# A change to a kernel

A Trainium2 kernel in raw Bass. Each change is traced through the code before it is run; then its result is given, and at the end why.

## The inputs

From the reference program:

~~~python
kernel_name = 'mk_dlrm_tower_d1_rec_r8_59ae17'
~~~

The reference program's inputs, by name, type and shape:

~~~text
dense_ctx: float32 [1024, 16]
ids: int32 [1024, 39]
tbl_0: float32 [125000, 16]
tbl_1: float32 [1250, 16]
tbl_2: float32 [12500, 16]
tbl_3: float32 [12500, 16]
tbl_4: float32 [1250, 16]
tbl_5: float32 [1250, 16]
tbl_6: float32 [1000, 16]
tbl_7: float32 [1250, 16]
tbl_8: float32 [1250, 16]
tbl_9: float32 [1000, 16]
tbl_10: float32 [12500, 16]
tbl_11: float32 [12500, 16]
tbl_12: float32 [125000, 16]
tbl_13: float32 [12500, 16]
tbl_14: float32 [12500, 16]
tbl_15: float32 [1000, 16]
tbl_16: float32 [1000, 16]
tbl_17: float32 [1000, 16]
tbl_18: float32 [1250, 16]
tbl_19: float32 [1000, 16]
tbl_20: float32 [125000, 16]
tbl_21: float32 [12500, 16]
tbl_22: float32 [12500, 16]
tbl_23: float32 [125000, 16]
tbl_24: float32 [125000, 16]
tbl_25: float32 [125000, 16]
tbl_26: float32 [1000, 16]
tbl_27: float32 [1000, 16]
tbl_28: float32 [125000, 16]
tbl_29: float32 [125000, 16]
tbl_30: float32 [1250, 16]
tbl_31: float32 [1250, 16]
tbl_32: float32 [125000, 16]
tbl_33: float32 [12500, 16]
tbl_34: float32 [125000, 16]
tbl_35: float32 [1000, 16]
tbl_36: float32 [1000, 16]
tbl_37: float32 [125000, 16]
tbl_38: float32 [125000, 16]
W_top1: float32 [272, 512]
b_top1: float32 [512]
W_top2: float32 [512, 256]
b_top2: float32 [256]
W_top3: float32 [256, 1]
L0_rec_W0: float32 [128, 1521, 1]
L0_rec_W1: float32 [128, 4992, 1]
~~~

## The kernel

This version passes the check below.

~~~python
import numpy as np
import concourse.bass as bass
from concourse import mybir
from contextlib import ExitStack
BATCH = 1024
F = 39
D = 16
H = 128
CTX = 16
M1, M2 = 512, 256
BT = 128
TILES = BATCH // BT
CB = 32
CHUNKS = BT // CB
COLS = CB * D
GROUPS = 4
GB = CB // GROUPS // 2
FO = F + 1
SHIFTS = ((0, 1, 6, 31), (0, 2, 12, 23), (0, 3, 7, 22))
LAST_SHIFTS = (0, 13)
SOURCES = 5
PAIRS = ((0, 1), (0, 2), (1, 2), (0, 3), (1, 3), (2, 3), (0, 4))
NP = len(PAIRS)
RUNS = tuple((j, min(k for k in range(NP) if PAIRS[k][1] == j), sum(p[1] == j for p in PAIRS))
             for j in range(1, SOURCES))
SPLIT_RUNS = 3
SPLIT = 6
KEPT = 3
PARTS = 3
HALF = (0, 20, F)
def fields_of(source):
    shifts = LAST_SHIFTS if source == 4 else [s[source] for s in SHIFTS]
    return [(F * g + p, (p + s) % F) for g, s in enumerate(shifts) for p in range(F)]
def build(nc, ids, tables, ctx_t, w0_ab, w0_ba, w1, select, select_t, own, ident, w_top1z, w_top1c,
          b_top1, w_top2, b_top2, w_top3, out):
    f32, f32r, bf16, i32 = mybir.dt.float32, mybir.dt.float32r, mybir.dt.bfloat16, mybir.dt.int32
    ALU, ACT = mybir.AluOpType, mybir.ActivationFunctionType
    with ExitStack() as stack:
        def sb(name, shape, dt=f32):
            return stack.enter_context(nc.sbuf_tensor(name, shape, dt))
        def ps(name, shape, dt=f32):
            return stack.enter_context(nc.psum_tensor(name, shape, dt))
        def sem(name):
            return stack.enter_context(nc.semaphore(name))
        w0ab_sb = sb("w0ab_sb", [128, NP, H])
        w0ba_sb = sb("w0ba_sb", [128, NP, H])
        w0_sb = sb("w0_sb", [128, NP, H])
        w0_hi = sb("w0_hi", [128, SPLIT, H], f32r)
        w0_lo = sb("w0_lo", [128, SPLIT, H], f32r)
        w1_sb = sb("w1_sb", [H, F, H])
        select_sb = sb("select_sb", [PARTS * F, SOURCES, 128], bf16)
        select_t_sb = sb("select_t_sb", [PARTS * F, F], bf16)
        select_f = sb("select_f", [PARTS * F, SOURCES, 128])
        select_t_f = sb("select_t_f", [PARTS * F, F])
        own_sb = sb("own_sb", [128, GB])
        ident_sb = sb("ident_sb", [128, 128])
        ident_bf = sb("ident_bf", [128, 128], bf16)
        wt1z_sb = sb("wt1z_sb", [128, 2, M1])
        wt1c_sb = sb("wt1c_sb", [CTX, M1])
        bt1_sb = sb("bt1_sb", [128, M1 // 128])
        wt2_sb = sb("wt2_sb", [128, M1 // 128, M2])
        bt2_sb = sb("bt2_sb", [128, M2 // 128])
        wt3_sb = sb("wt3_sb", [128, M2 // 128])
        ids_sb = [sb(f"ids_sb{h}", [BT, HALF[h + 1] - HALF[h]], i32) for h in range(2)]
        rows_sb = [sb(f"rows_sb{h}", [BT, HALF[h + 1] - HALF[h], D]) for h in range(2)]
        rest_sb = [sb(f"rest_sb{h}", [BT, HALF[h + 1] - HALF[h], D]) for h in range(2)]
        parts_sb = sb("parts_sb", [BT, D, PARTS * F], bf16)
        parts_t = sb("parts_t", [PARTS * F, BT, D], bf16)
        kept = sb("kept", [128, 2, KEPT, COLS])
        prods = sb("prods", [128, SPLIT, COLS])
        prods_hi = sb("prods_hi", [128, 2, SPLIT, COLS], f32r)
        prods_lo = sb("prods_lo", [128, 2, SPLIT, COLS], f32r)
        prods_whole = sb("prods_whole", [128, 2, NP - SPLIT, COLS])
        h1_sb = sb("h1_sb", [H, 2, COLS])
        h1t_sb = sb("h1t_sb", [128, 2, GROUPS, H])
        spread = sb("spread", [128, 2, GROUPS, GB, FO])
        gram = sb("gram", [H, FO, BT])
        z_sb = sb("z_sb", [128, 2, BT])
        ctx_sb = sb("ctx_sb", [CTX, BATCH])
        m1_sb = sb("m1_sb", [128, M1 // 128, BT])
        m2_sb = sb("m2_sb", [128, M2 // 128, BT])
        y_sb = sb("y_sb", [1, BATCH])
        source_ps = [ps(f"source_ps{i}", [128, COLS]) for i in range(2)]
        h1_ps = ps("h1_ps", [H, COLS])
        h1t_ps = ps("h1t_ps", [128, GROUPS, H])
        gram_ps = ps("gram_ps", [H, 2, 512])
        x_ps = ps("x_ps", [128, 512])
        top_ps = ps("top_ps", [128, 512])
        turned_ps = [x_ps[0:PARTS * F, :].bitcast(bf16),
                     h1t_ps[0:PARTS * F, :, :].rearrange("p g h -> p (g h)").bitcast(bf16)]
        ids_loaded = [sem(f"ids_loaded{h}") for h in range(2)]
        gathered = [sem(f"gathered{h}") for h in range(2)]
        front_loaded = sem("front_loaded")
        w0_loaded = sem("w0_loaded")
        w1_loaded = sem("w1_loaded")
        top_loaded = sem("top_loaded")
        y_stored = sem("y_stored")
        w0_ready = sem("w0_ready")
        constants_set = sem("constants_set")
        first_part = [sem(f"first_part{h}") for h in range(2)]
        first_rest = [sem(f"first_rest{h}") for h in range(2)]
        second_part = [sem(f"second_part{h}") for h in range(2)]
        parts_done = sem("parts_done")
        turned = sem("turned")
        turned_copied = [sem(f"turned_copied{r}") for r in range(2)]
        selected = sem("selected")
        source_kept = sem("source_kept")
        multiplied = sem("multiplied")
        rounded = sem("rounded")
        rest_ready = sem("rest_ready")
        h1_ready = sem("h1_ready")
        h1_copied = sem("h1_copied")
        h1_turned = sem("h1_turned")
        h1t_copied = sem("h1t_copied")
        x_turned = sem("x_turned")
        x_spread = sem("x_spread")
        gram_ready = sem("gram_ready")
        gram_copied = sem("gram_copied")
        z2_ready = sem("z2_ready")
        z_copied = sem("z_copied")
        m1_ready = sem("m1_ready")
        m1_copied = sem("m1_copied")
        m2_ready = sem("m2_ready")
        m2_copied = sem("m2_copied")
        y_ready = sem("y_ready")
        top_free = sem("top_free")
        block = stack.enter_context(nc.Block())
        def over_tiles(eng, body):
            body(0, True, False)
            with eng.Fori(1, TILES - 1) as t:
                body(t, False, False)
            body(TILES - 1, False, True)
        @block.sync
        def _(sp):
            def load_ids(t, first):
                for h in range(2):
                    if not first:
                        sp.wait_ge(gathered[h], 16 * (HALF[h + 1] - HALF[h]) * t)
                    rows = ids.rearrange("(t p) f -> t p f", p=BT)[bass.ds(t, 1), :, HALF[h]:HALF[h + 1]]
                    sp.dma_start(ids_sb[h][:, :], rows.rearrange("t p f -> p (t f)"))\
                      .then_inc(ids_loaded[h], 16)
            load_ids(0, True)
            for to, of in ((select_f, select), (select_t_f, select_t), (own_sb, own)):
                sp.dma_start(to[:], of).then_inc(front_loaded, 16)
            sp.dma_start(w0ab_sb[:], w0_ab).then_inc(w0_loaded, 16)
            sp.dma_start(w0ba_sb[:], w0_ba).then_inc(w0_loaded, 16)
            sp.dma_start(w1_sb[:], w1).then_inc(w1_loaded, 16)
            for to, of in ((wt1z_sb, w_top1z), (wt1c_sb, w_top1c), (bt1_sb, b_top1), (wt2_sb, w_top2),
                           (bt2_sb, b_top2), (wt3_sb, w_top3), (ctx_sb, ctx_t)):
                sp.dma_start(to[:], of).then_inc(top_loaded, 16)
            with sp.Fori(1, TILES) as t:
                load_ids(t, False)
            sp.wait_ge(top_free, 1 + TILES)
            sp.dma_start(out.rearrange("(a b) o -> a (b o)", a=1), y_sb[:, :]).then_inc(y_stored, 16)
            sp.wait_ge(y_stored, 16)
        @block.gpsimd
        def _(pool):
            def gather(t, first):
                for h in range(2):
                    pool.wait_ge(ids_loaded[h], 16 * (t + 1))
                    if not first:
                        pool.wait_ge(first_rest[h], t)
                        pool.wait_ge(ids_loaded[h], 16)
                    for f in range(HALF[h], HALF[h + 1]):
                        n = f - HALF[h]
                        pool.indirect_dma_start(
                            rows_sb[h][:, n, :], None, tables[f],
                            bass.IndirectOffsetOnAxis(ap=ids_sb[h][:, n:n + 1], axis=0),
                        ).then_inc(gathered[h], 16)
            gather(0, True)
            with pool.Fori(1, TILES) as t:
                gather(t, False)
        def part(which, h):
            lo = which * F
            return parts_sb[:, :, lo + HALF[h]:lo + HALF[h + 1]].rearrange("p d f -> p f d")
        @block.scalar
        def _(act):
            act.dma_start(ident_sb[:, :], ident).then_inc(front_loaded, 16)
            act.wait_ge(front_loaded, 64)
            for to, of in ((ident_bf, ident_sb), (select_sb, select_f), (select_t_sb, select_t_f)):
                act.activation(to[:], of[:], ACT.Copy).then_inc(constants_set, 1)
            def split(t, first):
                for h in range(2):
                    act.wait_ge(gathered[h], 16 * (HALF[h + 1] - HALF[h]) * (t + 1))
                    if h == 0 and not first:
                        act.wait_ge(turned, 2 * t)
                    act.activation(part(0, h), rows_sb[h][:, :, :], ACT.Copy).then_inc(first_part[h], 1)
                for h in range(2):
                    act.wait_ge(first_rest[h], t + 1)
                    act.activation(part(1, h), rest_sb[h][:, :, :], ACT.Copy).then_inc(second_part[h], 1)
            def copy_turned(t):
                act.wait_ge(turned, 2 * t + 1)
                act.activation(parts_t[:, :, 0:8], turned_ps[0].rearrange("p (d b) -> p b d", d=8),
                               ACT.Copy).then_inc(turned_copied[0], 1)
            def keep(n, c, j, first):
                act.wait_ge(selected, SOURCES * n + j + 1)
                if j == 0 and not first:
                    act.wait_ge(multiplied, len(RUNS) * (n - 1))
                act.activation(kept[:, c % 2, j, :], source_ps[(SOURCES * c + j) % 2][:, :], ACT.Copy)\
                   .then_inc(source_kept, 1)
            def round_products(n, c, r, first):
                _, k, many = RUNS[r]
                act.wait_ge(multiplied, len(RUNS) * n + r + 1)
                if r == 0 and not first:
                    act.wait_ge(h1_ready, n - 1)
                act.activation(prods_hi[:, c % 2, k:k + many, :], prods[:, k:k + many, :], ACT.Copy)\
                   .then_inc(rounded, 1)
            def copy_h1(n, c, first):
                act.wait_ge(h1_ready, n + 1)
                if not first:
                    act.wait_ge(h1_turned, n - 1)
                act.activation(h1_sb[:, c % 2, :], h1_ps[:, :], ACT.Copy).then_inc(h1_copied, 1)
            def copy_gram(n, c, pair, t):
                act.wait_ge(gram_ready, 2 * n + pair + 1)
                if c == 0 and pair == 0 and not (isinstance(t, int) and t == 0):
                    act.wait_ge(z_copied, 2 * t)
                to = gram[:, :, CB * c:CB * (c + 1)].rearrange("p f (s q) -> p f s q", s=2)
                act.activation(to[:, :, :, 2 * GB * pair:2 * GB * (pair + 1)],
                               gram_ps[:, :, 0:2 * GB * FO].rearrange("p s (b f) -> p f s b", f=FO), ACT.Copy)\
                   .then_inc(gram_copied, 1)
            def copy_h1t(n, c, first):
                act.wait_ge(h1_turned, n + 1)
                if not first:
                    act.wait_ge(gram_ready, 2 * (n - 1))
                act.activation(h1t_sb[:, c % 2, :, :], h1t_ps[:, :, :], ACT.Copy).then_inc(h1t_copied, 1)
            def tile(t, first, last):
                for c in range(CHUNKS):
                    n = CHUNKS * t + c
                    before, after = (c - 1) % CHUNKS, (c + 1) % CHUNKS
                    has_before, has_after = not (first and c == 0), not (last and c == CHUNKS - 1)
                    t_before = t - 1 if c == 0 else t
                    if has_after:
                        keep(n + 1, after, 0, first and c == 0)
                        keep(n + 1, after, 1, False)
                        keep(n + 1, after, 2, False)
                        round_products(n + 1, after, 0, first and c == 0)
                    if has_before:
                        copy_h1t(n - 1, before, first and c < 3)
                    if has_after:
                        round_products(n + 1, after, 1, False)
                    if has_before:
                        copy_gram(n - 1, before, 0, t_before)
                    if has_after:
                        round_products(n + 1, after, 2, False)
                    if has_before:
                        copy_gram(n - 1, before, 1, t_before)
                    if c == CHUNKS - 2 and not last:
                        copy_turned(t + 1)
                    copy_h1(n, c, first and c < 2)
                    if c == 1 and not last:
                        split(t + 1, False)
                if last:
                    copy_h1t(n, c, False)
                    copy_gram(n, c, 0, t)
                    copy_gram(n, c, 1, t)
            split(0, True)
            copy_turned(0)
            keep(0, 0, 0, True)
            keep(0, 0, 1, True)
            round_products(0, 0, 0, True)
            keep(0, 0, 2, True)
            round_products(0, 0, 1, True)
            round_products(0, 0, 2, True)
            over_tiles(act, tile)
        @block.vector
        def _(dve):
            def split(t):
                for h in range(2):
                    dve.wait_ge(first_part[h], t + 1)
                    dve.tensor_tensor(rest_sb[h][:, :, :], rows_sb[h][:, :, :], part(0, h), ALU.subtract)\
                       .then_inc(first_rest[h], 1)
                for h in range(2):
                    dve.wait_ge(second_part[h], t + 1)
                    dve.tensor_tensor(part(2, h), rest_sb[h][:, :, :], part(1, h), ALU.subtract)\
                       .then_inc(parts_done, 1)
            def copy_turned(t):
                dve.wait_ge(turned, 2 * t + 2)
                dve.tensor_copy(parts_t[:, :, 8:16], turned_ps[1].rearrange("p (d b) -> p b d", d=8))\
                   .then_inc(turned_copied[1], 1)
            def multiply(n, c, r, first):
                j, k, many = RUNS[r]
                dve.wait_ge(selected, SOURCES * n + j + 1)
                dve.wait_ge(source_kept, KEPT * n + min(j, KEPT - 1) + 1)
                if r == 0 and not first:
                    dve.wait_ge(h1_ready, n - 1)
                if r < SPLIT_RUNS:
                    if not (isinstance(n, int) and n == 0):
                        dve.wait_ge(rest_ready, SPLIT_RUNS * (n - 1) + r + 1)
                    to = prods[:, k:k + many, :]
                else:
                    to = prods_whole[:, c % 2, k - SPLIT:k - SPLIT + many, :]
                one = source_ps[(SOURCES * c + j) % 2][:, :].rearrange("p (o x) -> p o x", o=1)
                dve.tensor_tensor(to, one.to_broadcast([128, many, COLS]), kept[:, c % 2, 0:many, :],
                                  ALU.mult).then_inc(multiplied, 1)
            def rest(n, c, r):
                _, k, many = RUNS[r]
                dve.wait_ge(rounded, SPLIT_RUNS * n + r + 1)
                dve.tensor_tensor(prods_lo[:, c % 2, k:k + many, :], prods[:, k:k + many, :],
                                  prods_hi[:, c % 2, k:k + many, :].bitcast(f32), ALU.subtract)\
                   .then_inc(rest_ready, 1)
            def spread_x(n, c, first):
                dve.wait_ge(x_turned, n + 1)
                if not first:
                    dve.wait_ge(gram_ready, 2 * (n - 1))
                x = x_ps[:, 0:GROUPS * F].rearrange("p (g o f) -> p g o f", g=GROUPS, o=1)
                mask = own_sb[:, :].rearrange("p (g b f) -> p g b f", g=1, f=1)
                dve.tensor_tensor(spread[:, c % 2, :, :, 0:F],
                                  x.to_broadcast([128, GROUPS, GB, F]),
                                  mask.to_broadcast([128, GROUPS, GB, F]), ALU.mult).then_inc(x_spread, 1)
            def copy_z(t):
                dve.wait_ge(z2_ready, t + 1)
                dve.tensor_copy(z_sb[:, 1, :], top_ps[:, 0:BT]).then_inc(z_copied, 1)
                dve.wait_ge(gram_copied, 2 * CHUNKS * (t + 1))
                dve.tensor_copy(z_sb[:, 0, :], gram[:, F, :]).then_inc(z_copied, 1)
            def relu(ready, copied, to, bias, t):
                dve.wait_ge(ready, t + 1)
                for m in range(to.shape[1]):
                    dve.tensor_scalar(to[:, m, :], top_ps[:, m * BT:(m + 1) * BT], bias[:, m:m + 1], 0.0,
                                      ALU.add, ALU.max).then_inc(copied, 1)
            def copy_y(t):
                dve.wait_ge(y_ready, t + 1)
                dve.tensor_copy(y_sb[:, bass.ds(t * BT, BT)], top_ps[0:1, 0:BT]).then_inc(top_free, 1)
            def tile(t, first, last):
                for c in range(CHUNKS):
                    n = CHUNKS * t + c
                    after, is_first = (c + 1) % CHUNKS, first and c == 0
                    has_after = not (last and c == CHUNKS - 1)
                    if has_after:
                        multiply(n + 1, after, 0, is_first)
                        multiply(n + 1, after, 1, False)
                        rest(n + 1, after, 0)
                    if not first:
                        if c == 1:
                            copy_z(t - 1)
                        elif c == 2:
                            relu(m1_ready, m1_copied, m1_sb, bt1_sb, t - 1)
                        elif c == 3:
                            relu(m2_ready, m2_copied, m2_sb, bt2_sb, t - 1)
                    if has_after:
                        multiply(n + 1, after, 2, False)
                        rest(n + 1, after, 1)
                        multiply(n + 1, after, 3, False)
                        spread_x(n + 1, after, is_first)
                        rest(n + 1, after, 2)
                    if c == 1 and not last:
                        split(t + 1)
                    if c == 2 and not last:
                        copy_turned(t + 1)
                    if c == 3 and not first:
                        copy_y(t - 1)
                if last:
                    copy_z(t)
                    relu(m1_ready, m1_copied, m1_sb, bt1_sb, t)
                    relu(m2_ready, m2_copied, m2_sb, bt2_sb, t)
                    copy_y(t)
            dve.sem_inc(top_free, 1)
            dve.wait_ge(front_loaded, 64)
            dve.tensor_copy(spread[:, :, :, :, F:FO].rearrange("p s g b o -> p (s g) (b o)"),
                            own_sb[:, :].rearrange("p (s b) -> p s b", s=1)
                            .to_broadcast([128, 2 * GROUPS, GB])).then_inc(constants_set, 1)
            dve.wait_ge(w0_loaded, 32)
            dve.tensor_tensor(w0_sb[:], w0ab_sb[:], w0ba_sb[:], ALU.add).then_inc(w0_ready, 1)
            dve.wait_ge(w0_ready, 1)
            dve.tensor_copy(w0_hi[:], w0_sb[:, 0:SPLIT, :]).then_inc(w0_ready, 1)
            dve.wait_ge(w0_ready, 2)
            dve.tensor_tensor(w0_lo[:], w0_sb[:, 0:SPLIT, :], w0_hi[:].bitcast(f32), ALU.subtract)\
               .then_inc(w0_ready, 1)
            split(0)
            copy_turned(0)
            multiply(0, 0, 0, True)
            multiply(0, 0, 1, True)
            rest(0, 0, 0)
            multiply(0, 0, 2, True)
            rest(0, 0, 1)
            multiply(0, 0, 3, True)
            spread_x(0, 0, True)
            rest(0, 0, 2)
            over_tiles(dve, tile)
        @block.tensor
        def _(pe):
            def turn_parts(t, first):
                pe.wait_ge(parts_done, 2 * (t + 1))
                if not first:
                    pe.wait_ge(x_spread, CHUNKS * t)
                    pe.wait_ge(h1t_copied, CHUNKS * t - 2)
                for r in range(2):
                    for d in range(8):
                        last = pe.transpose(turned_ps[r][:, d * BT:(d + 1) * BT], parts_sb[:, 8 * r + d, :],
                                            ident_bf[:, :])
                    last.then_inc(turned, 1)
            def columns(c):
                return parts_t[:, c * CB:(c + 1) * CB, :].rearrange("p b d -> p (b d)")
            def source(n, c, j, t_next, first):
                if c == 0 and j == 0:
                    for r in range(2):
                        pe.wait_ge(turned_copied[r], t_next + 1)
                if j >= 2:
                    pe.wait_ge(source_kept, KEPT * n + j - 1)
                    if j >= 3:
                        pe.wait_ge(multiplied, len(RUNS) * n + j - 2)
                elif not first:
                    pe.wait_ge(multiplied, len(RUNS) * (n - 1) + 3 + j)
                pe.matmul(source_ps[(SOURCES * c + j) % 2][:, :], select_sb[:, j, :], columns(c),
                          start=True, stop=True).then_inc(selected, 1)
            def turn_x(n, c, first):
                if not first:
                    pe.wait_ge(x_spread, n)
                for g in range(GROUPS):
                    at = columns(c)[:, g * 128:(g + 1) * 128]
                    last = pe.matmul(x_ps[:, g * F:(g + 1) * F], at, select_t_sb[:, :], start=True, stop=True)
                last.then_inc(x_turned, 1)
            def layer1(n, c, k, first):
                if k == 0 and not first:
                    pe.wait_ge(h1_copied, n)
                r = PAIRS[k][1] - 1
                if r < SPLIT_RUNS:
                    if k == RUNS[r][1]:
                        pe.wait_ge(rest_ready, SPLIT_RUNS * n + r + 1)
                    hi, lo = prods_hi[:, c % 2, k, :], prods_lo[:, c % 2, k, :]
                    pe.matmul(h1_ps[:, :], w0_hi[:, k, :], lo, start=(k == 0), stop=False)
                    pe.matmul(h1_ps[:, :], w0_hi[:, k, :], hi, start=False, stop=False)
                    last = pe.matmul(h1_ps[:, :], w0_lo[:, k, :], hi, start=False, stop=(k == NP - 1))
                else:
                    if k == RUNS[r][1]:
                        pe.wait_ge(multiplied, len(RUNS) * n + r + 1)
                    last = pe.matmul(h1_ps[:, :], w0_sb[:, k, :], prods_whole[:, c % 2, k - SPLIT, :],
                                     start=(k == 0), stop=(k == NP - 1))
                if k == NP - 1:
                    last.then_inc(h1_ready, 1)
            def turn_h1(n, c, first):
                pe.wait_ge(h1_copied, n + 1)
                if not first:
                    pe.wait_ge(h1t_copied, n)
                for g in range(GROUPS):
                    last = pe.transpose(h1t_ps[:, g, :], h1_sb[:, c % 2, g * 128:(g + 1) * 128], ident_sb[:, :])
                last.then_inc(h1_turned, 1)
            def sum_d(n, c, pair, first):
                if pair == 0:
                    pe.wait_ge(h1t_copied, n + 1)
                    pe.wait_ge(x_spread, n + 1)
                if not (first and pair == 0):
                    pe.wait_ge(gram_copied, 2 * n + pair)
                for g in range(2):
                    for s in range(2):
                        rows = slice(64 * s, 64 * (s + 1))
                        last = pe.matmul(
                            gram_ps[:, s, GB * FO * g:GB * FO * (g + 1)],
                            h1t_sb[rows, c % 2, 2 * pair + g, :],
                            spread[rows, c % 2, 2 * pair + g, :, :].rearrange("p b f -> p (b f)"),
                            start=True, stop=True)
                last.then_inc(gram_ready, 1)
            def layer2(t, fields):
                if fields.start == 0:
                    pe.wait_ge(gram_copied, 2 * CHUNKS * (t + 1))
                    pe.wait_ge(top_free, t + 1)
                for f in range(F)[fields]:
                    last = pe.matmul(top_ps[:, 0:BT], w1_sb[:, f, :], gram[:, f, :], start=(f == 0),
                                     stop=(f == F - 1))
                if fields.stop == F:
                    last.then_inc(z2_ready, 1)
            def top1(t):
                pe.wait_ge(z_copied, 2 * (t + 1))
                for m in range(M1 // 128):
                    at, cols = top_ps[:, m * BT:(m + 1) * BT], slice(m * 128, (m + 1) * 128)
                    pe.matmul(at, wt1z_sb[:, 0, cols], z_sb[:, 0, :], start=True, stop=False)
                    pe.matmul(at, wt1z_sb[:, 1, cols], z_sb[:, 1, :], start=False, stop=False)
                    last = pe.matmul(at, wt1c_sb[:, cols], ctx_sb[:, bass.ds(t * BT, BT)], start=False, stop=True)
                last.then_inc(m1_ready, 1)
            def top2(t):
                pe.wait_ge(m1_copied, M1 // 128 * (t + 1))
                for m in range(M2 // 128):
                    for k in range(M1 // 128):
                        last = pe.matmul(top_ps[:, m * BT:(m + 1) * BT], wt2_sb[:, k, m * 128:(m + 1) * 128],
                                         m1_sb[:, k, :], start=(k == 0), stop=(k == M1 // 128 - 1))
                last.then_inc(m2_ready, 1)
            def top3(t):
                pe.wait_ge(m2_copied, M2 // 128 * (t + 1))
                for k in range(M2 // 128):
                    last = pe.matmul(top_ps[0:1, 0:BT], wt3_sb[:, k:k + 1], m2_sb[:, k, :], start=(k == 0),
                                     stop=(k == M2 // 128 - 1))
                last.then_inc(y_ready, 1)
            def tile(t, first, last):
                for c in range(CHUNKS):
                    n = CHUNKS * t + c
                    before, after = (c - 1) % CHUNKS, (c + 1) % CHUNKS
                    has_before, has_after = not (first and c == 0), not (last and c == CHUNKS - 1)
                    first_before = first and c == 1
                    def next_source(j):
                        if has_after:
                            source(n + 1, after, j, t + 1, False)
                    next_source(0)
                    next_source(1)
                    if not first:
                        if c == 1:
                            layer2(t - 1, slice(F // 3, F))
                        elif c == 2:
                            top1(t - 1)
                        elif c == 3:
                            top2(t - 1)
                    layer1(n, c, 0, first and c == 0)
                    next_source(2)
                    layer1(n, c, 1, False)
                    if has_before:
                        turn_h1(n - 1, before, first_before)
                    next_source(3)
                    layer1(n, c, 2, False)
                    if has_before:
                        sum_d(n - 1, before, 0, first_before)
                    layer1(n, c, 3, False)
                    next_source(4)
                    layer1(n, c, 4, False)
                    if has_after:
                        turn_x(n + 1, after, False)
                    if has_before:
                        sum_d(n - 1, before, 1, False)
                    if c == 3 and not first:
                        top3(t - 1)
                    layer1(n, c, 5, False)
                    if c == CHUNKS - 2 and not last:
                        turn_parts(t + 1, False)
                    layer1(n, c, 6, False)
                    if c == 0 and not first:
                        layer2(t - 1, slice(0, F // 3))
                if last:
                    turn_h1(n, c, False)
                    sum_d(n, c, 0, False)
                    sum_d(n, c, 1, False)
                    layer2(t, slice(0, F))
                    top1(t)
                    top2(t)
                    top3(t)
            pe.wait_ge(constants_set, 4)
            pe.wait_ge(front_loaded, 64)
            turn_parts(0, True)
            for j in range(SOURCES):
                source(0, 0, j, 0, True)
            turn_x(0, 0, True)
            pe.wait_ge(w0_ready, 3)
            pe.wait_ge(w1_loaded, 16)
            pe.wait_ge(top_loaded, 16 * 7)
            over_tiles(pe, tile)
def layouts(given):
    source = np.zeros((128, SOURCES), np.int64) - 1
    for i in range(SOURCES):
        for row, field in fields_of(i):
            source[row, i] = field
    w0 = np.concatenate([given["L0_rec_W0"].reshape(H, F * F), np.zeros((H, 1), np.float32)], axis=1)
    ab, ba = np.full((128, NP), F * F), np.full((128, NP), F * F)
    for k, (i, j) in enumerate(PAIRS):
        for row in range(128):
            a, b = source[row, i], source[row, j]
            if a >= 0 and b >= 0:
                ab[row, k] = a * F + b
                if a != b:
                    ba[row, k] = b * F + a
    select = np.zeros((PARTS, F, SOURCES, 128), np.float32)
    for i in range(SOURCES):
        for row, field in fields_of(i):
            select[:, field, i, row] = 1
    own = np.zeros((128, GB), np.float32)
    own[np.arange(128), np.arange(128) // D % GB] = 1
    ids = given["ids"].reshape(TILES, CHUNKS, 2, GROUPS, GB, F).transpose(0, 1, 3, 2, 4, 5)
    return {
        "ids": ids.reshape(BATCH, F),
        **{f"tbl_{f}": given[f"tbl_{f}"] for f in range(F)},
        "ctx_t": given["dense_ctx"].T,
        "w0_ab": w0.T[ab],
        "w0_ba": w0.T[ba],
        "w1": given["L0_rec_W1"].reshape(H, F, H).transpose(2, 1, 0),
        "select": select.reshape(PARTS * F, SOURCES, 128),
        "select_t": np.tile(np.eye(F, dtype=np.float32), (PARTS, 1)),
        "own": own,
        "ident": np.eye(128, dtype=np.float32),
        "w_top1z": given["W_top1"][:2 * H].reshape(2, H, M1).transpose(1, 0, 2),
        "w_top1c": given["W_top1"][2 * H:],
        "b_top1": given["b_top1"].reshape(M1 // 128, 128).T,
        "w_top2": given["W_top2"].reshape(M1 // 128, 128, M2).transpose(1, 0, 2),
        "b_top2": given["b_top2"].reshape(M2 // 128, 128).T,
        "w_top3": given["W_top3"].reshape(M2 // 128, 128).T,
    }
def kernel(**inputs):
    import concourse.bacc as bacc
    from concourse.bass_utils import run_bass_kernel_spmd
    nc = bacc.Bacc("TRN2", target_bir_lowering=False, num_devices=1)
    arrays = {n: np.ascontiguousarray(a) for n, a in layouts({n: np.asarray(a) for n, a in inputs.items()}).items()}
    args = {n: nc.dram_tensor(n, a.shape, mybir.dt.from_np(a.dtype), kind="ExternalInput").ap()
            for n, a in arrays.items()}
    tables = [args.pop(f"tbl_{f}") for f in range(F)]
    out = nc.dram_tensor("out", (BATCH, 1), mybir.dt.float32, kind="ExternalOutput").ap()
    build(nc, tables=tables, out=out, **args)
    r = run_bass_kernel_spmd(nc, [arrays], core_ids=[0])
    return r.results[0]["out"]
~~~

## The check

Each version is built for the chip and then run in the instruction-level simulator with its race detector on. The run must end, and the outputs must be finite and agree with the reference within bounds. A version can fail by a data race, a semaphore race, a deadlock, NaN or inf, wrong values, a read of memory that it has not written, or a refusal by the build. The simulator fills memory that was never written with NaN and refuses most reads of bytes that still belong to an earlier tile.

## Change 1, to the kernel above

~~~diff
--- before.py
+++ after.py
@@ -242,10 +242,10 @@
                         copy_gram(n - 1, before, 0, t_before)
                     if has_after:
                         round_products(n + 1, after, 2, False)
+                    if c == CHUNKS - 2 and not last:
+                        copy_turned(t + 1)
                     if has_before:
                         copy_gram(n - 1, before, 1, t_before)
-                    if c == CHUNKS - 2 and not last:
-                        copy_turned(t + 1)
                     copy_h1(n, c, first and c < 2)
                     if c == 1 and not last:
                         split(t + 1, False)
@@ -338,14 +338,15 @@
                             relu(m2_ready, m2_copied, m2_sb, bt2_sb, t - 1)
                     if has_after:
                         multiply(n + 1, after, 2, False)
+                        spread_x(n + 1, after, is_first)
                         rest(n + 1, after, 1)
                         multiply(n + 1, after, 3, False)
-                        spread_x(n + 1, after, is_first)
+                    if c == CHUNKS - 2 and not last:
+                        copy_turned(t + 1)
+                    if has_after:
                         rest(n + 1, after, 2)
                     if c == 1 and not last:
                         split(t + 1)
-                    if c == 2 and not last:
-                        copy_turned(t + 1)
                     if c == 3 and not first:
                         copy_y(t - 1)
                 if last:
@@ -503,21 +504,21 @@
                     if has_before:
                         turn_h1(n - 1, before, first_before)
                     next_source(3)
+                    if has_after:
+                        turn_x(n + 1, after, False)
                     layer1(n, c, 2, False)
+                    layer1(n, c, 3, False)
                     if has_before:
                         sum_d(n - 1, before, 0, first_before)
-                    layer1(n, c, 3, False)
                     next_source(4)
+                    if c == CHUNKS - 2 and not last:
+                        turn_parts(t + 1, False)
                     layer1(n, c, 4, False)
-                    if has_after:
-                        turn_x(n + 1, after, False)
-                    if has_before:
-                        sum_d(n - 1, before, 1, False)
                     if c == 3 and not first:
                         top3(t - 1)
                     layer1(n, c, 5, False)
-                    if c == CHUNKS - 2 and not last:
-                        turn_parts(t + 1, False)
+                    if has_before:
+                        sum_d(n - 1, before, 1, False)
                     layer1(n, c, 6, False)
                     if c == 0 and not first:
                         layer2(t - 1, slice(0, F // 3))
~~~

### Trace

**Step 1. Hunks in order.**
- ACT `tile`: at c == 2, `copy_turned(t + 1)` moves ahead of `copy_gram(n - 1, before, 1, ...)`. It touches `turned_ps[0]` (x_ps), `parts_t`, `turned`, `turned_copied[0]`, `gram_ps`, `gram_copied`.
- DVE `tile`: `spread_x(n + 1)` moves ahead of `rest(.., 1)` and `multiply(.., 3)`. `copy_turned(t + 1)` moves ahead of `rest(.., 2)`. They touch `spread`, `x_ps`, `x_spread`, `h1t_ps`, `parts_t`.
- PE `tile`: `turn_x(n + 1)` moves up behind source 3. `sum_d(.., 0)` goes after layer1 k=3. `turn_parts(t + 1)` goes behind source 4. `sum_d(.., 1)` goes after layer1 k=5. They touch `x_ps`, `h1t_ps`, `gram_ps`, `gram_ready`, `turned`.

**Step 2. ACT order at c == 2.** Does `copy_turned` ahead of gram pair 1 block anything that `turn_parts` needs? ACT waits for `turned >= 2 * t + 1` with its argument t+1; for t=0 that is 3. PE reaches `turn_parts` after `sum_d(n - 1, before, 0)`. That one waits `gram_copied >= 2(n-1)`, which is 2 at n=2, supplied by both copies of tile n=0 in the previous iteration. `copy_h1t(1)` comes earlier on ACT, so `h1t_copied` reaches 2, meeting `CHUNKS * t - 2` = 2. The ACT move alone makes no cycle.

**Step 3. Reads of parts_t before its overwrite.** In iteration c=2, `source(3, 3, j)` for j=0..4 and `turn_x(3, ...)` read columns of the old tile. In the new PE order both still stand before `turn_parts`. The Trainium skill's TensorE page says matmuls start and complete in program order, so the `turned` increment covers those reads. The first use of the new `parts_t` waits on `turned_copied[r] >= t_next + 1` at c=3, and it also precedes the next `turn_h1` and `turn_x`. The aliasing of x_ps and h1t_ps is therefore kept safe.

**Step 4. First trips of the moved turn_x and spread_x.** At t=0, c=0, n=0: `turn_x(1)` waits `x_spread >= 1`, given by the prologue. `spread_x(1, 1, True)` skips the gram wait. At c=1, n=1: `turn_x(2)` waits `x_spread >= 2`, given in c=0. `spread_x(2)` waits `gram_ready >= 2 * (2 - 1)` = 2, which `sum_d(0, 0, 1)` gives after layer1 k=5.

Can PE get there while DVE sits in `spread_x(2)`? Source 4 waits `multiplied >= 4*2 + 2` = 10, and runs 0 and 1 of n=2 supply this ahead of the spread. Layer1 of n=1 waits on `rest_ready` up to 6 and `multiplied >= 8`, all from the previous iteration. `sum_d(0, 0, 1)` waits `gram_copied >= 1`. ACT reaches that copy after `round_products(2, .., 1)`, which needs only `multiplied` 10. The trip goes through.

**Step 5. Trip c=2, t=0, n=2.** Here `turn_parts(1, False)` stands before layer1 k=4. It executes `pe.wait_ge(x_spread, CHUNKS * t)` with t=1, so `x_spread >= 4`. Increments so far are spreads 0, 1 and 2, giving 3. The fourth comes from `spread_x(3, 3, False)` in this DVE iteration; `is_first` is false because c is 2.

That call runs `dve.wait_ge(gram_ready, 2 * (n - 1))` with n=3, so `gram_ready >= 4`. The increments are: `sum_d(0, 0)` 1, `sum_d(0, 1)` 2, `sum_d(1, 0)` 3, `sum_d(1, 1)` 4. PE issues `sum_d(1, 1, 1, False)` only after layer1 k=5, behind `turn_parts`.

Is another supplier of either count present? `gram_ready` is incremented only in `sum_d`, and `x_spread` only in `spread_x`. PE waits on `x_spread` 4, while DVE waits on `gram_ready` 4, which PE holds behind its own wait. The cycle closes. In the previous order `sum_d(.., 1)` stood before `turn_parts`, so the count 4 arrived first.

**Step 6. The other engines.** ACT at c=2 passes `round_products(3, 3, 2)`, since `multiply(3, 3, 2)` precedes the spread, and then stops in `copy_turned(1)` on `turned >= 3`. Only the blocked `turn_parts` would raise it past 2. Sync and Pool cannot raise any of these counts.

**Step 7. Remaining places.** `spread_x` ahead of `rest(.., 1)` delays only `rest_ready` for n+1, which PE needs in the next iteration. The spread slot and gram bank waits are unchanged. No unordered access was found in the trips before the stall.

**Step 8. Weighing.** The cycle PE `x_spread >= 4` against DVE `gram_ready >= 4` is independent of timing and occurs in the first tile at c=2. Nothing found precedes it, so the forecast is a deadlock.

Verdict before the run: it deadlocks (chance of passing: 2 in 100).

### Result

The version deadlocked.

~~~text
DeadlockException: Deadlock detected!
simulate(): machine quiescent with 9 timeline(s) still parked — deadlock:
  Core 0: PE waits for DVE, DVE waits for PE.
  The program has branches, so an instruction said to be still to come may never run.
  Core 0: PE is stuck at I-1482 (EventSemaphore, just before kernel.py:389): x_spread (Sem131) is 3 and must be >= 4. DVE I-910 (TensorTensor, kernel.py:307) would add 1, but DVE is stuck at it; 8 more instructions would add to it.
  Core 0: DVE is stuck at I-910 (TensorTensor, kernel.py:307): gram_ready (Sem132) is 3 and must be >= 4. PE I-1509 (Matmult, kernel.py:447) would add 1, but comes 26 instructions after I-1482, where PE is stuck; 20 more instructions would add to it.
  Core 0: PL is stuck at I-225 (EventSemaphore, just before kernel.py:166): first_rest0 (Sem113) is 2 and must be >= 3. DVE I-1065 (TensorTensor, kernel.py:270) would add 1, but comes 70 instructions after I-910, where DVE is stuck.
  Core 0: SP is stuck at I-2421 (FusedRegOps, just before kernel.py:140): gathered0 (Sem102) is 960 and must be >= 1280. PL I-228 (DMACopy, kernel.py:166) adds 16 on each pass of its loop, and PL is stuck in that loop at I-225; 19 more instructions would add to it.
  Core 0: ACT is stuck at I-441 (Activation, kernel.py:193): turned (Sem118) is 2 and must b
~~~

## Trying a fix

Step 5 found this fault: PE is stuck with `x_spread` at 3, needing 4, and DVE with `gram_ready` at 3, needing 4. The repair tried here issues `sum_d(n - 1, before, 1, False)` before `turn_parts(t + 1, False)`; moving only the latter keeps every other move.

~~~diff
--- before.py
+++ after.py
@@ -512,6 +512,4 @@
                         sum_d(n - 1, before, 0, first_before)
                     next_source(4)
-                    if c == CHUNKS - 2 and not last:
-                        turn_parts(t + 1, False)
                     layer1(n, c, 4, False)
                     if c == 3 and not first:
@@ -520,4 +518,6 @@
                     if has_before:
                         sum_d(n - 1, before, 1, False)
+                    if c == CHUNKS - 2 and not last:
+                        turn_parts(t + 1, False)
                     layer1(n, c, 6, False)
                     if c == 0 and not first:
~~~

`sum_d(1, 1, 1, False)` needs `gram_copied >= 3`, which ACT supplies before `copy_turned(1)`. It raises `gram_ready` to 4, `spread_x(3)` raises `x_spread` to 4, and `turn_parts` then releases both copies. The `turned_copied` waits still precede reuse of `x_ps` and `h1t_ps`. The moved `turn_x` and `spread_x` keep their waits. A race hidden by the stall remains a small risk; none was found in the recount. Chance of passing: 94 in 100.

The patched version passed the check.

The run confirms that the patched order ends without a race and with values in bounds; it was not run on a chip. The patch cures the fault without an added wait. It gives up one part of the change: `turn_parts` is back between layer1 k=5 and k=6, so its early issue behind source 4 is lost. The other moves stay, but no run tested them one by one.

## Why change 1 failed

A wait can be met only if its supplier does not stand behind another wait that depends on it. This follows from the in-order queues and the code's counts. With two slots, `spread_x` for chunk n + 1 has to wait for the pair 1 `sum_d` of chunk n - 1. The passing kernel was protected by issuing that `sum_d` before `turn_parts`. A chip would hang too, since the semaphore waits themselves are circular.

The trace in hindsight. The forecast of a deadlock was right, and step 5 decided it. Step 6's stop of ACT is confirmed as well.

Step 7 is false in "delays only `rest_ready` for n+1": `multiply(n + 1, after, 3, False)` now also stands behind `spread_x`, so its `multiplied` increment is delayed too. This does not affect the verdict. The result also bears out step 4 on the c = 1 trip, since `gram_ready` stands at 3. Step 3's order around the overwrite of `parts_t` was not reached in the failing run; the patched version got past it and passed.

To carry over. When a block is moved past another on one in-order queue, list the increments it carries and check whether the block now ahead of it waits, directly or through the waits of other engines, for one of them. Compute both counts at the trip where they meet.
